# A change to a kernel

A Trainium2 kernel in raw Bass. Each change is traced through the code before it is run; then its result is given, and at the end why.

## The inputs

From the reference program:

~~~python
kernel_name = 'mk_hybrid_d1_jaxref_r8_379b2b'
~~~

The reference program's inputs, by name, type and shape:

~~~text
L0_attn_a_x: float32 [4, 512, 128]
L0_attn_a_Wq: float32 [128, 128]
L0_attn_a_Wk: float32 [128, 128]
L0_attn_a_Wv: float32 [128, 128]
L0_attn_a_Wo: float32 [128, 128]
L0_attn_a_bo: float32 [128]
L0_attn_b_A: float32 [256, 16]
L0_attn_b_Bm: float32 [256, 16]
L0_attn_b_Cm: float32 [16, 256]
L0_attn_b_Dv: float32 [256]
L0_attn_b_W_dt: float32 [256, 1]
L0_attn_b_conv_w: float32 [256, 1, 3]
L0_attn_b_W_in: float32 [512, 128]
L0_attn_b_W_out: float32 [128, 256]
L0_ffn_Wg: float32 [8, 128]
L0_ffn_bg: float32 [8]
L0_ffn_bias: float32 [8]
L0_ffn_W1: float32 [8, 512, 128]
L0_ffn_b1: float32 [8, 512]
L0_ffn_W2: float32 [8, 128, 512]
L0_ffn_b2: float32 [8, 128]
L0_ffn_Ws1: float32 [512, 128]
L0_ffn_bs1: float32 [512]
L0_ffn_Ws2: float32 [128, 512]
L0_ffn_bs2: float32 [128]
~~~

## The kernel

This version passes the check below. Parts that the changes do not touch are left out, as marked.

~~~python
from contextlib import ExitStack
import numpy as np
import concourse.bass as bass
from concourse import mybir
ALU = mybir.AluOpType
ACT = mybir.ActivationFunctionType
AX = mybir.AxisListType
F32 = mybir.dt.float32
F16 = mybir.dt.float16
I32 = mybir.dt.int32
BF16 = mybir.dt.bfloat16
P = 128
D = 128
B = 4
L = 512
TT = L // P
H = 16
HD = D // H
W2 = 64
MAX_AT = 6 * HD
E = 8
X = E + 1
F = 512
C = F // P
N = 16
ED = 256
K = 3
STEP_AT = 32
EPS = 1e-5
NEG_ROOT = 100.0
FFNS = 2
HP = H // 2
PAIRS = B * HP
QUADS = PAIRS // 2
MAX_UNITS = ((0, 1), (2,), (3,))
PROB_UNITS = ((0,), (1,), (2, 3))
PROB_AT = (0, L, 2 * L - P)
PROBS = sum(L - P * j for j in range(TT))
OW = 32
VW = 16
Q = 4
PIECES = 8
PIECE = X * F // PIECES
PRODUCTS = [(0, 0), (1, 0), (0, 1)]
ORDER = [E] + list(range(E))
GATE_PAD = 16
FFN_LINKS = 7
SCAN_LINKS = 9
X_SCALE = 2.0 ** 12
TOP = 2.0 ** 14
EXPONENT = 0x7F800000
TINY = 2.0 ** -60
RING = 3
def ring_order():
    order = [("xn", 0), ("qk", 0), ("v", 0), ("kT", 0, 0), ("qT", 0, 0), ("kT", 0, 1), ("qT", 0, 1)]
    order += [("S", 0, u) for u in range(3)]
    for n in range(PAIRS):
        a, p = divmod(n, HP)
        after = n + 1 < PAIRS
        if after:
            order += [("S", n + 1, 0), ("S", n + 1, 1)]
        order += [("T", n, 0)]
        if after:
            order += [("S", n + 1, 2)]
        order += [("T", n, 1)]
        if n >= 2 and n % 2 == 0:
            order += [("w", n // 2 - 1)]
        order += [("T", n, 2)]
        if a >= 1 and p == 1:
            order += [("at", a - 1)]
        if a >= 1 and p == 2:
            order += [("wo", a - 1)]
        if a + 1 < B:
            order += {0: [("xn", a + 1)], 1: [("qk", a + 1), ("v", a + 1)],
                      5: [("kT", a + 1, 0), ("qT", a + 1, 0)], 6: [("kT", a + 1, 1), ("qT", a + 1, 1)]}.get(p, [])
    return order + [("w", QUADS - 1), ("at", B - 1), ("wo", B - 1)]
TURN = {unit: i for i, unit in enumerate(ring_order())}
NT = 2 * B * L // P + E - 1
ROWS = 17 * 1024
TILES_OF = B * L // P
XG, GT, HT, YT = 4, 3, 3, 4
LAG = 3
S_AT = TILES_OF
ROW_AT = S_AT + NT
BASE_AT = ROW_AT + NT
ONES_AT = BASE_AT + E
MOD_AT = ONES_AT + E
PART_AT = MOD_AT + 1
GRIDS = PART_AT + 3
BANKS = 8
def bank_order():
    order = [("wa",), ("sw",)]
    def of_shared(r, b):
        return [("su", r, b, c) for c in range(C)]
    def of_tiles(r):
        for k in range(NT + LAG):
            if k < NT:
                yield ("tr", r, k)
            if 1 <= k <= NT:
                yield ("up", r, k - 1)
            if k >= LAG:
                yield ("dn", r, k - LAG)
    for i in range(B + 1):
        if i < B:
            order += [("gx", 0, i)]
        if i >= 1:
            order += [("gr", 0, i - 1)] + of_shared(0, i - 1)
        if i < B:
            order += [("gg", 0, i)]
        if i >= 1:
            order += [("rt", 0, i - 1), ("sd", 0, i - 1), ("ba", 0, i - 1)]
    order += of_tiles(0)
    for i in range(B + 2):
        if 1 <= i <= B:
            order += [("y", i - 1, 0), ("y", i - 1, 1)]
        if i < B:
            order += [("sx", i)]
        if i >= 2:
            order += [("gr", 1, i - 2)]
        if i < B:
            order += [("dt", i), ("xs", i, 0), ("xs", i, 1), ("xc", i, 0), ("xc", i, 1)]
        if i >= 2:
            order += of_shared(1, i - 2)
        if 1 <= i <= B:
            order += [("mo", i - 1)]
        if i >= 2:
            order += [("rt", 1, i - 2), ("sd", 1, i - 2), ("ba", 1, i - 2)]
        if 1 <= i <= B:
            order += [("gx", 1, i - 1), ("gg", 1, i - 1)]
    return order + list(of_tiles(1))
AT = {unit: i for i, unit in enumerate(bank_order())}
def bank_of(unit):
    return AT[unit] % BANKS
def count_of(unit):
    return AT[unit] // BANKS + 1
def uses(r, s, of, n):
    return r * len(range(s % of, n, of)) + s // of + 1
def hybrid_block_kernel(nc, x_in, wqkv_in, wo_in, bo_in, w1_in, b1_in, w2_in, b2_in, wg_in, gate_rows_in,
                        a_in, bm_in, cm_in, dv_in, wdt_in, conv_in, win_in, win_rows_in, wout_in, b1e_in, grids_in,
                        counts_in,
                        cos_in, sin_in, ident_dram, neg_eye_in, mask_qk_in, mask_kq_in, out):
    with ExitStack() as ctx:
        def sb(name, shape, dt=F32):
            return ctx.enter_context(nc.sbuf_tensor(name, shape, dt))
        def sem(name):
            return ctx.enter_context(nc.semaphore(name))
        ps = ctx.enter_context(nc.psum_tensor("ps", [P, 8, 512], F32))
# ... lines 148 to 247 left out
        def part(t, at, shape, dt=F32):
            size = int(np.prod(shape)) * (1 if dt == F32 else 2) // (1 if dt == F32 else 4)
            names = " ".join("abcd"[:len(shape)])
            sizes = dict(zip("abcd", shape))
            flat = t[:, at:at + size]
            return (flat if dt == F32 else flat.bitcast(dt)).rearrange(f"p ({names}) -> p {names}", **sizes)
        xf = part(heads_arena, 0, [2, TT, D])
        xnT2 = part(heads_arena, 1024, [2, L])
# ... lines 256 to 287 left out
        rows_dram = nc.dram_tensor("rows_dram", [ROWS, 2 * D], F16, kind="Internal")
        y_dram = nc.dram_tensor("y_dram", [ROWS, D], F32, kind="Internal")
# ... lines 290 to 312 left out
        split_done = sem("split_done")
        q2T_made = sem("q2T_made")
        q2T_ready = sem("q2T_ready")
        pv_cleared = sem("pv_cleared")
        pv_made = sem("pv_made")
# ... lines 318 to 361 left out
        def whole(t):
            return t[:] if not isinstance(t, bass.AP) else t
        def whole_row(t):
            return t.rearrange("p e f -> p (e f)" if len(t.shape) == 3 else "p e c d -> p (e c d)")
        def piece_of(t, piece):
            return whole_row(t)[:, piece * PIECE:(piece + 1) * PIECE]
        PV_BANK = 6
        Q2_BANK = 7
        def slot_of(unit):
            return TURN[unit] % RING
        def bank(unit, k=0):
            return 2 * slot_of(unit) + k
        def filled(unit):
            return TURN[unit] // RING + 1
        def half_bank(n):
            return ps[:, Q2_BANK, (n % 2) * (L // 2):(n % 2 + 1) * (L // 2)].bitcast(BF16)
        @block.sync
        def _(sp):
# ... lines 380 to 397 left out
            def tiles(r):
                def load(s):
                    sp.wait_ge(bank_full[bank_of(("tr", r, s - XG))], count_of(("tr", r, s - XG))) if s >= XG else None
                    row = sp.value_load(tile_row[0:1, s:s + 1], min_val=0, max_val=ROWS - P)
                    sp.dma_start(xg[:, s % XG, :], rows_dram.ap()[bass.ds(row, P), :]).then_inc(xg_loaded[s % XG], 16)
                def store(s):
                    sp.wait_ge(bank_free[bank_of(("dn", r, s))], count_of(("dn", r, s)))
                    row = sp.value_load(tile_row[0:1, s:s + 1], min_val=0, max_val=ROWS - P)
                    sp.dma_start(y_dram.ap()[bass.ds(row, P), :], y_t[:, s % YT, :]).then_inc(y_stored[s % YT], 16)
# ... lines 407 to 423 left out
            def inverse_root(n):
                pool.wait_ge(var_ready, n + 1)
                nc.gpsimd.tensor_tensor(rstd[:], var_eps[:], minus_half[:], ALU.pow).then_inc(rstd_ready, 1)
# ... lines 427 to 443 left out
            def add_bias(a):
                pool.wait_ge(xna_ready, (a + 1) * TT)
                nc.gpsimd.tensor_tensor(x_all[:, a], x_all[:, a], bo[:].unsqueeze(1).broadcast_to([P, TT, D]),
                                        ALU.add).then_inc(bias_added, 1)
            steps = [0]
            def link(ins):
                steps[0] += 1
                ins.then_inc(pool_step, 1)
                pool.wait_ge(pool_step, steps[0])
            def by_head(t):
                return t.rearrange("p t (k h d) -> p t k h d", k=2, h=H)
# ... lines 455 to 462 left out
                    def all_heads(table, part):
                        x = table[:, t, :, part]
                        return x.unsqueeze(2).broadcast_to([P, 2, H, x.shape[2]])
# ... lines 466 to 472 left out
                def q_slot(n):
                    return qt[:, :, :, n * HD:(n + 1) * HD]
                def k_slot(n):
                    return k_tok[:, :, :, n * HD:(n + 1) * HD]
# ... lines 477 to 503 left out
            def next_root():
                inverse_root(norms[0])
                norms[0] += 1
# ... lines 507 to 532 left out
            def scatter(r, b):
                g = r * B + b
                pool.wait_ge(idx_ready, g + 1)
                pool.wait_ge(rows_ready, g + 1)
                for t in range(TT):
                    for k in range(2):
                        nc.gpsimd.indirect_dma_start(rows_dram.ap(), bass.IndirectOffsetOnAxis(ap=idx[:, r, b, t, k:k + 1], axis=0),
                                                     xrow[:, b % 2, t].rearrange("p k d -> p (k d)"), None).then_inc(scattered[b], 16)
            def gather(r, b):
                if b == 0:
                    for q in range(YT):
                        pool.wait_ge(y_stored[q], 16 * (r + 1) * len(range(q, NT, YT)))
                if (r, b) >= (0, 2):
                    pool.wait_ge(combined, r * B + b - 1)
                for k in range(2):
                    for t in range(TT):
                        nc.gpsimd.indirect_dma_start(yg[:, b % 2, k, t, :], None, y_dram.ap(),
                                                     bass.IndirectOffsetOnAxis(ap=idx[:, r, b, t, k:k + 1], axis=0)
                                                     ).then_inc(gathered[b % 2], 16)
            for i in range(B + 1):
                if i < B:
                    next_root()
                if i == 0:
                    bias_table()
                if i < B:
                    split_rows(0, i)
                if i >= 1:
                    scatter(0, i - 1)
            for i in range(B + 2):
                if i < B:
                    gather(0, i)
                    next_root()
                    pool.wait_ge(xsf_ready, TT * (i + 1))
                    nc.gpsimd.tensor_tensor(x_all[:, i], x_all[:, i], xsf[:, i % 2], ALU.add).then_inc(residual_ready, 1)
                if i >= 2:
                    scatter(1, i - 2)
                if 1 <= i <= B:
                    next_root()
                    split_rows(1, i - 1)
            for b in range(B):
                gather(1, b)
        @block.scalar
        def _(act):
            def take(unit):
                act.wait_ge(slot_full[slot_of(unit)], filled(unit))
                return bank(unit)
            def queries_with_max(n):
                act.wait_ge(q2T_made, n + 1)
                nc.scalar.copy(q2T[:, n % 2, :], half_bank(n)).then_inc(q2T_ready, 1)
            def exps(n, u):
                of = take(("T", n, u))
                if u == 0 and n >= 2:
                    act.wait_ge(pv_made, n - 1)
                size = sum(L - P * j for j in PROB_UNITS[u])
                nc.scalar.activation(probs[:, n % 2, :, PROB_AT[u]:PROB_AT[u] + size], ps[:, of:of + 2, 0:size],
                                     ACT.Exp).then_inc(slot_free[slot_of(("T", n, u))], 1)
            def take_weighed(g):
                act.wait_ge(pv_made, 2 * g + 2)
                nc.scalar.copy(weighed[:], ps[:, PV_BANK, :]).then_inc(weighed_ready, 1)
            def pre_tokens(a):
                of = take(("xn", a))
                nc.scalar.copy(xnT[:], ps[:, of, :]).then_inc(slot_free[slot_of(("xn", a))], 1)
            def pre_queries_keys(a):
                of = take(("qk", a))
                nc.scalar.copy(qk_sb[:].rearrange("p t d -> p (t d)"),
                               ps[:, of:of + 2, :].rearrange("p a l -> p (a l)")).then_inc(slot_free[slot_of(("qk", a))], 1)
            def pre_values(a):
                of = take(("v", a))
                nc.scalar.copy(v_tok[:, a % 2, :, :, 0:HD],
                               ps[:, of, :].rearrange("p (t h d) -> p t h d", t=TT, h=H)).then_inc(slot_free[slot_of(("v", a))], 1)
            def pre_keys(a, half):
                of = take(("kT", a, half))
                nc.scalar.copy(kT[:, a % 2, 4 * half:4 * half + 4, :].rearrange("p a l -> p (a l)"),
                               ps[:, of:of + 2, :].rearrange("p a l -> p (a l)").bitcast(BF16)
                               ).then_inc(slot_free[slot_of(("kT", a, half))], 1)
            def post_tokens(a):
                of = take(("at", a))
                nc.scalar.copy(attT[:], ps[:, of, :]).then_inc(slot_free[slot_of(("at", a))], 1)
            def take_high_weights(k, piece):
                raw, parts, scale = ((w1_raw, w1, up_scale), (w2_raw, w2, down_scale))[k]
                if k == 0 and piece == 0:
                    act.wait_ge(scales_ready, 1)
                raw, high = piece_of(raw, piece), piece_of(parts[:, 0], piece)
                nc.scalar.activation(high, raw, ACT.Identity, scale=scale[:]).then_inc(high_ready, 1)
            pre_tokens(0)
            act.wait_ge(pads_set, 5)
            pre_values(0)
            pre_keys(0, 0)
            pre_keys(0, 1)
            for n in range(PAIRS):
                a, p = divmod(n, HP)
                queries_with_max(n)
                exps(n, 0)
                if n >= 2 and n % 2 == 0:
                    take_weighed(n // 2 - 1)
                exps(n, 1)
                exps(n, 2)
                if a >= 1 and p == 1:
                    post_tokens(a - 1)
                if a + 1 < B:
                    if p == 0:
                        pre_tokens(a + 1)
                    if p == 1:
                        pre_queries_keys(a + 1)
                        pre_values(a + 1)
                    if p in (5, 6):
                        pre_keys(a + 1, p - 5)
                if 11 <= n < 27:
                    take_high_weights((n - 11) // PIECES, (n - 11) % PIECES)
            take_weighed(QUADS - 1)
            post_tokens(B - 1)
            def take2(unit):
                act.wait_ge(bank_full[bank_of(unit)], count_of(unit))
                return bank_of(unit)
            of = take2(("wa",))
            nc.scalar.copy(wa[:], ps[0:N, of, 0:1]).then_inc(bank_free[of], 1)
            of = take2(("sw",))
            nc.scalar.copy(step_w[:], ps[:, of, 0:STEP_AT + N]).then_inc(bank_free[of], 1)
            def tokens_T(r, b):
                g = r * B + b
                of = take2(("gx", r, b))
                if g >= 2:
                    act.wait_ge(x16_ready, g - 1)
                nc.scalar.copy(xnT2[:, b % 2, :], ps[:, of, :]).then_inc(bank_free[of], 1)
            def gates(r, b):
                g = r * B + b
                of = take2(("gg", r, b))
                act.wait_ge(pads_set, 6)
                if g >= 2:
                    act.wait_ge(route_ready, g - 1)
                nc.scalar.activation(score[:, b % 2, :, 0:E], ps[:, of, 0:TT * E].rearrange("p (t e) -> p t e", t=TT),
                                     ACT.Sigmoid).then_inc(bank_free[of], 1)
            def shared_hidden(r, b):
                g = r * B + b
                for c in range(C):
                    of = take2(("su", r, b, c))
                    if c == 0 and g >= 1:
                        act.wait_ge(own_low_ready, 2 * g)
                    nc.scalar.activation(hid[:, c, :], ps[:, of, :], ACT.Gelu, bias=b1[:, E * C + c:E * C + c + 1],
                                         scale=up_back[:]).then_inc(bank_free[of], 1)
                    if c % 2 == 1:
                        act.wait_ge(bank_free[of], count_of(("su", r, b, c)))
                        act.wait_ge(bank_free[bank_of(("su", r, b, c - 1))], count_of(("su", r, b, c - 1)))
                        if g >= 1:
                            before = ("sd", (g - 1) // B, (g - 1) % B)
                            act.wait_ge(bank_full[bank_of(before)], count_of(before))
                        two = slice(c - 1, c + 1)
                        nc.scalar.activation(hid16[:, 0, two], hid[:, two], ACT.Identity,
                                             scale=hid_scale[:]).then_inc(own_high_ready, 1)
            def route_T(r, b):
                g = r * B + b
                of = take2(("rt", r, b))
                if g >= 1:
                    before = ("ba", (g - 1) // B, (g - 1) % B)
                    act.wait_ge(bank_full[bank_of(before)], count_of(before))
                nc.scalar.copy(routeT[:], ps[0:X, of, :]).then_inc(bank_free[of], 1)
            def tiles(r):
                for s in range(NT):
                    n = r * NT + s
                    of = take2(("up", r, s))
                    if n >= HT:
                        act.wait_ge(low_t_ready, n - HT + 1)
                    nc.scalar.activation(hid_t[:, n % HT, :], ps[:, of, :], ACT.Gelu, scale=up_back[:]).then_inc(bank_free[of], 1)
                    act.wait_ge(bank_free[of], count_of(("up", r, s)))
                    if n >= HT:
                        before = ("dn", (n - HT) // NT, (n - HT) % NT)
                        act.wait_ge(bank_full[bank_of(before)], count_of(before))
                    nc.scalar.activation(hid16_t[:, n % HT, 0, :], hid_t[:, n % HT, :], ACT.Identity,
                                         scale=hid_scale[:]).then_inc(high_t_ready, 1)
            def scan_first(b):
                of = take2(("sx", b))
                if b >= 2:
                    act.wait_ge(bank_full[bank_of(("xc", b - 2, 1))], count_of(("xc", b - 2, 1)))
                nc.scalar.copy(xsT[:, b % 2, :], ps[:, of, :]).then_inc(bank_free[of], 1)
# ... lines 707 to 722 left out
            def scan_gates(b):
                for c in range(2):
                    act.wait_ge(bank_free[bank_of(("y", b, c))], count_of(("y", b, c)))
                    if b >= 1:
                        act.wait_ge(z_ready, 2 * (b - 1) + c + 1)
                    nc.scalar.activation(gate[:, c, :], y[:, c, :], ACT.Sigmoid).then_inc(gate_ready, 1)
# ... lines 729 to 740 left out
                    scan_first(i)
                if 1 <= i <= B:
                    scan_gates(i - 1)
                if i < B:
                    scan_projected(i)
                if i >= 2:
                    shared_hidden(1, i - 2)
                    route_T(1, i - 2)
                if 1 <= i <= B:
                    tokens_T(1, i - 1)
                    gates(1, i - 1)
            tiles(1)
        @block.tensor
        def _(pe):
            def give(unit):
                if filled(unit) > 1:
                    pe.wait_ge(slot_free[slot_of(unit)], filled(unit) - 1)
                return bank(unit)
            def read_by(unit):
                pe.wait_ge(slot_free[slot_of(unit)], filled(unit))
            def pre_tokens(a):
                to = give(("xn", a))
                for t in range(TT):
                    pe.wait_ge(xna_ready, a * TT + t + 1)
                    mm = pe.transpose(ps[:, to, t * P:(t + 1) * P], xn[:, t, :], ident[:])
                mm.then_inc(slot_full[slot_of(("xn", a))], 1)
            def pre_queries_keys(a):
                to = give(("qk", a))
                read_by(("xn", a))
                for t in range(TT):
                    o = (t % 2) * 2 * D
                    mm = pe.matmul(ps[:, to + t // 2, o:o + 2 * D], xnT[:, t * P:(t + 1) * P], wqkv[:, 0:2 * D],
                                   start=True, stop=True)
                mm.then_inc(slot_full[slot_of(("qk", a))], 1)
            def pre_values(a):
                to = give(("v", a))
                for t in range(TT):
                    mm = pe.matmul(ps[:, to, t * D:(t + 1) * D], xnT[:, t * P:(t + 1) * P],
                                   wqkv[:, 2 * D:3 * D], start=True, stop=True)
                mm.then_inc(slot_full[slot_of(("v", a))], 1)
            def pair_T(to, tok, p):
                for t in range(TT):
                    mm = pe.transpose(to[:, t * P:(t + 1) * P],
                                      tok[:, t, 2 * p:2 * p + 2, :].rearrange("p h w -> p (h w)"), ident16[:])
                return mm
            def pre_T(a, name, half):
                to = give((name, a, half))
                if name == "kT" and half == 0:
                    pe.wait_ge(roped, a + 1)
                four = ps[:, to:to + 2, :].rearrange("p a l -> p (a l)").bitcast(BF16).rearrange("p (a l) -> p a l", a=4)
                for k in range(4):
                    mm = pair_T(four[:, k, :], k_tok[:] if name == "kT" else q_tok[:, a % 2], 4 * half + k)
                mm.then_inc(slot_full[slot_of((name, a, half))], 1)
            def scores(n, u):
                a, p = divmod(n, HP)
                to = give(("S", n, u))
                if u == 0 and p % 4 == 0:
                    read_by(("kT", a, p // 4))
                    read_by(("qT", a, p // 4))
                o = 0
                for t in MAX_UNITS[u]:
                    keys = P * (t + 1)
                    for h in range(2):
                        rows = slice(W2 * h, W2 * h + MAX_AT)
                        pe.matmul(ps[:, to + h, o:o + keys], q1T[rows, a % 2, p, t * P:(t + 1) * P],
                                  kT[rows, a % 2, p, 0:keys], start=True, stop=False)
                    for r in range(2):
                        for h in range(2):
                            rows = slice(W2 * h, W2 * h + W2)
                            mm = pe.matmul(ps[:, to + h, o + keys - P:o + keys], neg_eye[rows, r, :], mask_qk[rows, r, :],
                                           start=False, stop=(r == 1))
                    o += keys
                mm.then_inc(slot_full[slot_of(("S", n, u))], 1)
            def queries_with_max(n):
                a, p = divmod(n, HP)
                pe.wait_ge(split_done, n + 1)
                pair_T(half_bank(n), q_tok[:, a % 2], p).then_inc(q2T_made, 1)
            def scores_T(n, u):
                a, p = divmod(n, HP)
                to = give(("T", n, u))
                if u == 0:
                    pe.wait_ge(q2T_ready, n + 1)
                o = 0
                for j in PROB_UNITS[u]:
                    size = L - P * j
                    for h in range(2):
                        rows = slice(W2 * h, W2 * h + MAX_AT + 2)
                        pe.matmul(ps[:, to + h, o:o + size], kT[rows, a % 2, p, j * P:(j + 1) * P],
                                  q2T[rows, n % 2, j * P:L], start=True, stop=False)
                    for r in range(2):
                        for h in range(2):
                            rows = slice(W2 * h, W2 * h + W2)
                            mm = pe.matmul(ps[:, to + h, o:o + P], neg_eye[rows, r, :], mask_kq[rows, r, :],
                                           start=False, stop=(r == 1))
                    o += size
                mm.then_inc(slot_full[slot_of(("T", n, u))], 1)
            def weigh_values(n):
                a, p = divmod(n, HP)
                if p == 0:
                    read_by(("v", a))
                if n == 0:
                    pe.wait_ge(pv_cleared, 1)
                if n >= 2 and n % 2 == 0:
                    pe.wait_ge(weighed_ready, n // 2)
                read_by(("T", n, 2))
                for u in range(3):
                    at = PROB_AT[u]
                    for j in PROB_UNITS[u]:
                        size = L - P * j
                        for h in range(2):
                            quadrant = OW * (2 * (p % 2) + h)
                            mm = pe.matmul(ps[quadrant:quadrant + VW, PV_BANK, j * P:L], v_tok[:, a % 2, j, 2 * p + h, :],
                                           probs[:, n % 2, h, at:at + size], start=(j == 0), stop=(j == TT - 1))
                        at += size
                mm.then_inc(pv_made, 1)
            def weighed_T(g):
                to = give(("w", g))
                pe.wait_ge(weighed_ready, g + 1)
                for t in range(TT):
                    mm = pe.transpose(ps[:, to, t * P:(t + 1) * P], weighed[:, t * P:(t + 1) * P], ident[:])
                mm.then_inc(slot_full[slot_of(("w", g))], 1)
            def post_tokens(a):
                to = give(("at", a))
                read_by(("w", 4 * a + 3))
                for t in range(TT):
                    mm = pe.transpose(ps[:, to, t * P:(t + 1) * P], att[:, t, :], ident[:])
                mm.then_inc(slot_full[slot_of(("at", a))], 1)
            def project(a):
                to = give(("wo", a))
                read_by(("at", a))
                for t in range(TT):
                    mm = pe.matmul(ps[:, to, t * D:(t + 1) * D], attT[:, t * P:(t + 1) * P], wo[:], start=True, stop=True)
                mm.then_inc(slot_full[slot_of(("wo", a))], 1)
            pe.wait_ge(ident_in, 16)
            pre_tokens(0)
            pe.wait_ge(consts_in, 16 * len(attn_loads))
            pre_queries_keys(0)
            pre_values(0)
            pe.wait_ge(ident16_ready, 1)
            pe.wait_ge(pads_set, 6)
            for half in range(2):
                pre_T(0, "kT", half)
                pre_T(0, "qT", half)
            for u in range(3):
                scores(0, u)
            for n in range(PAIRS):
                a, p = divmod(n, HP)
                after = n + 1 < PAIRS
                if after:
                    scores(n + 1, 0)
                    scores(n + 1, 1)
                queries_with_max(n)
                if n >= 1:
                    weigh_values(n - 1)
                scores_T(n, 0)
                if after:
                    scores(n + 1, 2)
                scores_T(n, 1)
                if n >= 2 and n % 2 == 0:
                    weighed_T(n // 2 - 1)
                scores_T(n, 2)
                if a >= 1 and p == 1:
                    post_tokens(a - 1)
                if a >= 1 and p == 2:
                    project(a - 1)
                if a + 1 < B:
                    if p == 0:
                        pre_tokens(a + 1)
                    if p == 1:
                        pre_queries_keys(a + 1)
                        pre_values(a + 1)
                    if p in (5, 6):
                        pre_T(a + 1, "kT", p - 5)
                        pre_T(a + 1, "qT", p - 5)
            weigh_values(PAIRS - 1)
            weighed_T(QUADS - 1)
            post_tokens(B - 1)
            project(B - 1)
            read_by(("wo", B - 1))
            pe.wait_ge(scan_in, 16 * len(scan_loads))
            pe.wait_ge(ffn_in, 16 * len(ffn_loads))
            pe.wait_ge(low_ready, 2 * PIECES)
            given = [0]
            def give2(unit):
                assert AT[unit] == given[0], unit
                given[0] += 1
                if AT[unit] >= BANKS:
                    pe.wait_ge(bank_free[bank_of(unit)], count_of(unit) - 1)
                return bank_of(unit)
            def read2(unit):
                pe.wait_ge(bank_free[bank_of(unit)], count_of(unit))
            def full(unit, mm):
                mm.then_inc(bank_full[bank_of(unit)], 1)
            to = give2(("wa",))
            for c in range(2):
                mm = pe.matmul(ps[0:N, to, 0:1], a_mat[:, c, :], wdt[:, c:c + 1], start=(c == 0), stop=(c == 1))
            full(("wa",), mm)
            to = give2(("sw",))
            pe.wait_ge(wb_ready, 1)
            for c in range(2):
                mm = pe.matmul(ps[:, to, 0:STEP_AT + N], win_rows[:, c, :], step_inner[:, c, :], start=(c == 0), stop=(c == 1))
            full(("sw",), mm)
            def tokens_T(r, b):
                g = r * B + b
                to = give2(("gx", r, b))
                for t in range(TT):
                    pe.wait_ge(xf_ready, g * TT + t + 1)
                    mm = pe.transpose(ps[:, to, t * P:(t + 1) * P], xf[:, b % 2, t, :], ident[:])
                full(("gx", r, b), mm)
            def gates(r, b):
                to = give2(("gg", r, b))
                read2(("gx", r, b))
                pe.matmul(ps[:, to, 0:TT * E], ones[:], gate_rows[:].rearrange("r t e -> r (t e)"), start=True,
                          stop=False, skip_group_check=True)
                for t in range(TT):
                    mm = pe.matmul(ps[:, to, t * E:(t + 1) * E], xnT2[:, b % 2, t * P:(t + 1) * P], wg[:], start=False,
                                   stop=True, skip_group_check=True)
                full(("gg", r, b), mm)
            def ranks(r, b):
                to = give2(("gr", r, b))
                pe.wait_ge(sel_ready, r * B + b + 1)
                flat = sel[:].rearrange("p t e -> p (t e)")
                pe.matmul(ps[:, to, 0:TT * E], counts[:, 0, :], flat, start=True, stop=False, skip_group_check=True)
                for k in range(TT):
                    mm = pe.matmul(ps[:, to, (k + 1) * E:(TT + 1) * E], counts[:, 1, :], flat[:, 0:(TT - k) * E],
                                   start=False, stop=(k == TT - 1), skip_group_check=True)
                full(("gr", r, b), mm)
            def shared_up(r, b):
                pe.wait_ge(x16_ready, r * B + b + 1)
                for c in range(C):
                    to = give2(("su", r, b, c))
                    for k, (w, v) in enumerate(PRODUCTS):
                        mm = pe.matmul(ps[:, to, :], w1[:, w, E, c * P:(c + 1) * P], x16T[:, b % 2, v, :],
                                       start=(k == 0), stop=(k == 2))
                    full(("su", r, b, c), mm)
            def route_T(r, b):
                to = give2(("rt", r, b))
                pe.wait_ge(route_ready, r * B + b + 1)
                for t in range(TT):
                    mm = pe.transpose(ps[0:X, to, t * P:(t + 1) * P], route[:, t, :], ident[:])
                full(("rt", r, b), mm)
# ... lines 982 to 993 left out
            def bias_outputs(r, b):
                to = give2(("ba", r, b))
                read2(("rt", r, b))
                for t in range(TT):
                    mm = pe.matmul(ps[:, to, t * D:(t + 1) * D], routeT[:, t * P:(t + 1) * P], b2[:], start=True, stop=True)
                full(("ba", r, b), mm)
# ... lines 1000 to 1003 left out
                def turn(s):
                    to = give2(("tr", r, s))
                    pe.wait_ge(xg_loaded[s % XG], 16 * uses(r, s, XG, NT))
                    half = ps[:, to, 0:P].bitcast(F16)
                    for v in range(2):
                        mm = pe.transpose(half[:, v * P:(v + 1) * P], xg[:, s % XG, v * D:(v + 1) * D], ident_f16[:])
                    full(("tr", r, s), mm)
# ... lines 1011 to 1040 left out
            def scan_first(b):
                to = give2(("sx", b))
                for t in range(TT):
                    pe.wait_ge(xsf_ready, b * TT + t + 1)
                    mm = pe.transpose(ps[:, to, t * P:(t + 1) * P], xsf[:, b % 2, t, :], ident[:])
                full(("sx", b), mm)
# ... lines 1047 to 1059 left out
            def scan_outputs(b):
                pe.wait_ge(state_ready, b + 1)
                for c in range(2):
                    to = give2(("y", b, c))
                    mm = pe.matmul(ps[:, to, :], cm[:, c * P:(c + 1) * P], state[:, b % 2, :], start=True, stop=True)
                    full(("y", b, c), mm)
# ... lines 1066 to 1108 left out
        def _(dve):
            class Links:
                def __init__(self, semaphore):
                    self.semaphore, self.n = semaphore, 0
                def __call__(self, ins):
                    self.n += 1
                    ins.then_inc(self.semaphore, 1)
                    dve.wait_ge(self.semaphore, self.n)
# ... lines 1117 to 1119 left out
            def take(unit):
                dve.wait_ge(slot_full[slot_of(unit)], filled(unit))
                return bank(unit)
            def norm_stats(src, link):
                for t in range(TT):
                    ins = nc.vector.bn_stats(stats[:, t, :], src[:, t, :])
                link(ins)
                mean_e, sq_e, mean_o, sq_o = (stats[:, :, i] for i in (1, 2, 4, 5))
                nc.vector.tensor_tensor(mean_sum[:], mean_e, mean_o, ALU.add)
                nc.vector.tensor_tensor(mean_dif[:], mean_e, mean_o, ALU.subtract)
                link(nc.vector.scalar_tensor_tensor(sq_sum[:], sq_e, D * EPS, sq_o, ALU.add, ALU.add))
                nc.vector.tensor_scalar(mean[:], mean_sum[:], 0.5, None, ALU.mult)
                link(nc.vector.scalar_tensor_tensor(mean_dif[:], mean_dif[:], 0.25, mean_dif[:], ALU.mult, ALU.mult))
                nc.vector.scalar_tensor_tensor(var_eps[:], sq_sum[:], 1.0 / D, mean_dif[:], ALU.mult,
                                               ALU.add).then_inc(var_ready, 1)
            def norm_apply(n, src, to, ready):
                dve.wait_ge(rstd_ready, n + 1)
                for t in range(TT):
                    nc.vector.tensor_scalar(to[:, t, :], src[:, t, :], mean[:, t:t + 1], rstd[:, t:t + 1],
                                            ALU.subtract, ALU.mult).then_inc(ready, 1)
# ... lines 1140 to 1146 left out
                    def all_heads(table, part):
                        x = table[:, t, :, part]
                        return x.unsqueeze(2).broadcast_to([P, 2, H, x.shape[2]])
# ... lines 1150 to 1157 left out
                def q_slot(n):
                    return q_tok[:, 0, :, :, n * HD:(n + 1) * HD]
                def k_slot(n):
                    return k_tok[:, :, :, n * HD:(n + 1) * HD]
# ... lines 1162 to 1175 left out
            def pre_queries(a, half):
                of = take(("qT", a, half))
                nc.vector.tensor_copy(q1T[:, a % 2, 4 * half:4 * half + 4, :].rearrange("p a l -> p (a l)"),
                                      ps[:, of:of + 2, :].rearrange("p a l -> p (a l)").bitcast(BF16)
                                      ).then_inc(slot_free[slot_of(("qT", a, half))], 1)
            def row_max(n, u):
                p = n % HP
                of, o = take(("S", n, u)), 0
                for t in MAX_UNITS[u]:
                    keys = P * (t + 1)
                    ins = nc.vector.tensor_reduce(row_maxima[:, t, 2 * p:2 * p + 2], ps[:, of:of + 2, o:o + keys],
                                                  AX.X, ALU.max)
                    o += keys
                ins.then_inc(slot_free[slot_of(("S", n, u))], 1)
            def split_max(n):
                a, p = divmod(n, HP)
                heads = slice(2 * p, 2 * p + 2)
                for u in range(3):
                    dve.wait_ge(slot_free[slot_of(("S", n, u))], filled(("S", n, u)))
                core_link(nc.vector.tensor_copy(q_tok[:, a % 2, :, heads, MAX_AT], row_maxima[:, :, heads]))
                core_link(nc.vector.tensor_tensor(max_rest[:], row_maxima[:, :, heads],
                                                  q_tok[:, a % 2, :, heads, MAX_AT], ALU.subtract))
                nc.vector.tensor_copy(q_tok[:, a % 2, :, heads, MAX_AT + 1], max_rest[:]).then_inc(split_done, 1)
            def divide(g):
                a, q = divmod(g, 4)
                of = take(("w", g))
                if q == 0 and a >= 1:
                    dve.wait_ge(slot_full[slot_of(("at", a - 1))], filled(("at", a - 1)))
                sums = ps[:, of, :].rearrange("p (t h w) -> p t h w", t=TT, h=Q)
                core_link(nc.vector.reciprocal(rec[:], sums[:, :, :, HD]))
                nc.vector.tensor_tensor(att[:, :, Q * q * HD:Q * (q + 1) * HD].rearrange("p t (h d) -> p t h d", h=Q),
                                        sums[:, :, :, 0:HD], rec[:].unsqueeze(3).broadcast_to([P, TT, Q, HD]),
                                        ALU.mult).then_inc(slot_free[slot_of(("w", g))], 1)
            def attention_post(a):
                of = take(("wo", a))
                dve.wait_ge(bias_added, a + 1)
                nc.vector.tensor_tensor(x_all[:, a].rearrange("p t d -> p (t d)"), ps[:, of, :],
                                        x_all[:, a].rearrange("p t d -> p (t d)"),
                                        ALU.add).then_inc(slot_free[slot_of(("wo", a))], 1)
            steps = [0]
            def prep(ins):
                steps[0] += 1
                ins.then_inc(prep_step, 1)
                dve.wait_ge(prep_step, steps[0])
            def find_tops(k, piece):
                n = k * PIECES + piece
                if n == 0:
                    dve.wait_ge(ffn_in, 16 * len(ffn_loads))
                nc.vector.tensor_reduce(tops_part[:, n:n + 1], piece_of((w1_raw, w2_raw)[k], piece), AX.X, ALU.max,
                                        apply_absolute_value=True).then_inc(tops_part_ready, 1)
            def join_tops():
                dve.wait_ge(tops_part_ready, 2 * PIECES)
                nc.vector.tensor_reduce(tops[:, 0:2], tops_part[:].rearrange("p (k n) -> p k n", k=2), AX.X, ALU.max)
                nc.vector.tensor_reduce(tops[:, 2:3], b1[:], AX.X, ALU.max,
                                        apply_absolute_value=True).then_inc(tops_found, 1)
            def take_low_weights(k, piece):
                raw, parts, scale = ((w1_raw, w1, up_scale), (w2_raw, w2, down_scale))[k]
                raw, high, low = (piece_of(t, piece) for t in (raw, parts[:, 0], parts[:, 1]))
                dve.wait_ge(high_ready, k * PIECES + piece + 1)
                nc.vector.scalar_tensor_tensor(low, raw, scale[:], high, ALU.mult,
                                               ALU.subtract).then_inc(low_ready, 1)
            def set_scales():
                dve.wait_ge(bounds_ready, 1)
                prep(nc.vector.scalar_tensor_tensor(bounds[:, 3:4], bounds[:, 0:1], float(D), bounds[:, 2:3],
                                                    ALU.mult, ALU.add))
                prep(nc.vector.tensor_scalar(bounds[:], bounds[:], TINY, None, ALU.max))
                prep(nc.vector.tensor_scalar(powers[:].bitcast(I32), bounds[:].bitcast(I32), EXPONENT, None,
                                             ALU.bitwise_and))
                prep(nc.vector.reciprocal(inverses[:], powers[:]))
                nc.vector.tensor_scalar(up_scale[:], inverses[:, 0:1], TOP, None, ALU.mult)
                nc.vector.tensor_scalar(down_scale[:], inverses[:, 1:2], TOP, None, ALU.mult)
                nc.vector.tensor_scalar(hid_scale[:], inverses[:, 3:4], TOP, None, ALU.mult)
                nc.vector.tensor_scalar(up_back[:], powers[:, 0:1], 1.0 / (TOP * X_SCALE), None, ALU.mult)
                prep(nc.vector.tensor_scalar(back_root[:], powers[:, 1:2], 1.0 / (TOP * TOP), None, ALU.mult))
                nc.vector.tensor_tensor(down_back[:], back_root[:], powers[:, 3:4], ALU.mult).then_inc(scales_ready, 1)
            def scan_weights():
                dve.wait_ge(scan_in, 16 * len(scan_loads))
                dve.wait_ge(pads_set, 6)
                for c in range(2):
                    ins = nc.vector.tensor_scalar(step_inner[:, c, 0:N], bm[:, c, :], wdt[:, c:c + 1], None, ALU.mult)
                ins.then_inc(wb_ready, 1)
            nc.vector.memset(ps[:, PV_BANK, :], 0.0).then_inc(pv_cleared, 1)
            dve.wait_ge(x_loaded[0], 16)
            norm_stats(x_all[:, 0], pre_link)
            dve.wait_ge(ident_in, 16)
            nc.vector.tensor_copy(ident_f16[:], ident[:])
            nc.vector.tensor_copy(ident16[:], ident[:]).then_inc(ident16_ready, 1)
            norm_apply(0, x_all[:, 0], xn, xna_ready)
            dve.wait_ge(consts_in, 16 * len(attn_loads))
            dve.wait_ge(pads_set, 3)
            rope_first()
            dve.wait_ge(x_loaded[1], 16)
            norm_stats(x_all[:, 1], pre_link)
            pre_queries(0, 0)
            pre_queries(0, 1)
            for u in range(3):
                row_max(0, u)
            split_max(0)
            for n in range(PAIRS):
                a, p = divmod(n, HP)
                if p == 0 and a + 1 < B:
                    norm_apply(a + 1, x_all[:, a + 1], xn, xna_ready)
                if n + 1 < PAIRS:
                    for u in range(3):
                        row_max(n + 1, u)
                    split_max(n + 1)
                if n >= 2 and n % 2 == 0:
                    divide(n // 2 - 1)
                if a >= 1 and p == 2:
                    attention_post(a - 1)
                if a + 1 < B and p in (5, 6):
                    pre_queries(a + 1, p - 5)
                if p == HP - 1 and a + 2 < B:
                    dve.wait_ge(x_loaded[a + 2], 16)
                    norm_stats(x_all[:, a + 2], pre_link)
                if n < 8:
                    find_tops(2 * n // PIECES, 2 * n % PIECES)
                    find_tops((2 * n + 1) // PIECES, (2 * n + 1) % PIECES)
                if n == 7:
                    join_tops()
                if n == 10:
                    set_scales()
                if 12 <= n < 28:
                    take_low_weights((n - 12) // PIECES, (n - 12) % PIECES)
                if n == 28:
                    scan_weights()
            divide(QUADS - 1)
            attention_post(B - 1)
            def take2(unit):
                dve.wait_ge(bank_full[bank_of(unit)], count_of(unit))
                return bank_of(unit)
            norms = [B]
            def next_apply(src, to, ready):
                norm_apply(norms[0], src, to, ready)
                norms[0] += 1
            def tokens(r, b):
                g = r * B + b
                if g >= 2:
                    before = ("gx", (g - 2) // B, (g - 2) % B)
                    dve.wait_ge(bank_full[bank_of(before)], count_of(before))
                    dve.wait_ge(rows_ready, g - 1)
                next_apply(x_all[:, b], xf[:, b % 2], xf_ready)
            def tokens_split(r, b):
                g = r * B + b
                dve.wait_ge(bank_free[bank_of(("gx", r, b))], count_of(("gx", r, b)))
                if g >= 2:
                    before = ("su", (g - 2) // B, (g - 2) % B, C - 1)
                    dve.wait_ge(bank_full[bank_of(before)], count_of(before))
                post_link(nc.vector.tensor_scalar(x16T[:, b % 2, 0, :], xnT2[:, b % 2, :], X_SCALE, None, ALU.mult))
                nc.vector.scalar_tensor_tensor(x16T[:, b % 2, 1, :], xnT2[:, b % 2, :], X_SCALE, x16T[:, b % 2, 0, :],
                                               ALU.mult, ALU.subtract).then_inc(x16_ready, 1)
            def choose(r, b):
                g = r * B + b
                sc = score[:, b % 2]
                dve.wait_ge(bank_free[bank_of(("gg", r, b))], count_of(("gg", r, b)))
                for t in range(TT):
                    ins = nc.vector.max(best[:, t, :], sc[:, t, :])
                post_link(ins)
                post_link(nc.vector.tensor_copy(taken[:, :, 0:2], best[:, :, 0:2]))
                nc.vector.memset(spacer[:], 0.0)
                for t in range(TT):
                    ins = nc.vector.match_replace(left[:, t, :], taken[:, t, :], sc[:, t, :], -2.0)
                post_link(ins)
                if g >= 1:
                    for name in ("gr", "rt"):
                        before = (name, (g - 1) // B, (g - 1) % B)
                        dve.wait_ge(bank_full[bank_of(before)], count_of(before))
                nc.vector.tensor_scalar(sel[:], left[:, :, 0:E], -1.5, None, ALU.is_lt).then_inc(sel_ready, 1)
                dve.wait_ge(sel_ready, g + 1)
                nc.vector.tensor_tensor(route[:, :, 0:E], sc[:, :, 0:E], sel[:], ALU.mult).then_inc(route_ready, 1)
                dve.wait_ge(route_ready, g + 1)
            def place(r, b):
                g = r * B + b
                if b == 0:
                    post_link(nc.vector.tensor_copy(filled_rows[:], grids[:, BASE_AT:BASE_AT + E]))
                of = take2(("gr", r, b))
                earlier = ps[:, of, 0:(TT + 1) * E].rearrange("p (t e) -> p t e", e=E)
                post_link(nc.vector.tensor_tensor(rows_of[:], earlier[:, 0:TT], filled_rows[:].unsqueeze(1).broadcast_to([P, TT, E]),
                                                  ALU.add))
                nc.vector.tensor_tensor(filled_rows[:], earlier[:, TT], filled_rows[:], ALU.add).then_inc(bank_free[of], 1)
                post_link(nc.vector.tensor_tensor(rows_of[:], rows_of[:], sel[:], ALU.mult))
                nc.vector.tensor_reduce(two_rows[:, :, 1], rows_of[:], AX.X, ALU.max)
# ... lines 1358 to 1384 left out
            def shared_low(r, b):
                g = r * B + b
                for half in range(2):
                    two = slice(2 * half, 2 * half + 2)
                    dve.wait_ge(own_high_ready, g * 2 + half + 1)
                    nc.vector.scalar_tensor_tensor(hid16[:, 1, two], hid[:, two], hid_scale[:], hid16[:, 0, two], ALU.mult,
                                                   ALU.subtract).then_inc(own_low_ready, 1)
# ... lines 1392 to 1409 left out
                def low(s):
                    n = r * NT + s
                    dve.wait_ge(high_t_ready, n + 1)
                    nc.vector.scalar_tensor_tensor(hid16_t[:, n % HT, 1, :], hid_t[:, n % HT, :], hid_scale[:],
                                                   hid16_t[:, n % HT, 0, :], ALU.mult, ALU.subtract).then_inc(low_t_ready, 1)
                def results(s):
                    of = take2(("dn", r, s))
                    if r * NT + s >= YT:
                        if s >= YT or r == 1:
                            dve.wait_ge(y_stored[s % YT], 16 * (uses(r, s, YT, NT) - 1))
                    nc.vector.tensor_copy(y_t[:, s % YT, :], ps[:, of, 0:D]).then_inc(bank_free[of], 1)
# ... lines 1421 to 1438 left out
            def scan_apply(b):
                if b >= 2:
                    dve.wait_ge(residual_ready, b - 1)
                    dve.wait_ge(bank_full[bank_of(("sx", b - 2))], count_of(("sx", b - 2)))
                next_apply(x_all[:, b], xsf[:, b % 2], xsf_ready)
# ... lines 1444 to 1479 left out
            def scan_z(b):
                for c in range(2):
                    dve.wait_ge(gate_ready, b * 2 + c + 1)
                    post_link(nc.vector.tensor_tensor(diff[:, c, :], diff[:, c, :], gate[:, c, :], ALU.mult))
                    if b >= 1:
                        dve.wait_ge(bank_full[bank_of(("mo", b - 1))], count_of(("mo", b - 1)))
                    nc.vector.tensor_tensor(z[:, c, :], diff[:, c, :], y[:, c, :], ALU.add).then_inc(z_ready, 1)
            def scan_add(b):
                of = take2(("mo", b))
                dve.wait_ge(residual_ready, b + 1)
                x_flat = x_all[:, b].rearrange("p t d -> p (t d)")
                nc.vector.tensor_tensor(x_flat, ps[:, of, :], x_flat, ALU.add).then_inc(bank_free[of], 1)
                dve.wait_ge(bank_free[of], count_of(("mo", b)))
# ... lines 1493 to 1540 left out
def shape_constants():
# ... lines 1542 to 1546 left out
    def table(a):
        a = np.broadcast_to(a.reshape(TT, P, 1, HD), (TT, P, 2, HD)) * scale
        return a.transpose(1, 0, 2, 3).astype(np.float32)
    def halves(a):
        return np.tile(a.reshape(2, W2, P).transpose(1, 0, 2), (2, 1, 1)).astype(mybir.dt.np(BF16))
# ... lines 1552 to 1567 left out
def kernel(**inputs):
# ... lines 1569 to 1575 left out
    arrays = {
# ... lines 1577 to 1595 left out
        "b1e": np.tile(a["L0_ffn_b1"], (3, 1)),
# ... lines 1597 to 1600 left out
    for name, v in arrays.items():
        v = np.ascontiguousarray(v)
        given[f"in_{name}"] = v
        args.append(nc.dram_tensor(f"in_{name}", v.shape, mybir.dt.from_np(v.dtype), kind="ExternalInput").ap())
    out = nc.dram_tensor("out_x", (B, L, D), F32, kind="ExternalOutput").ap()
# ... lines 1606 to 1609 left out
~~~

## The check

Each version is built for the chip and then run in the instruction-level simulator with its race detector on. The run must end, and the outputs must be finite and agree with the reference within bounds. A version can fail by a data race, a semaphore race, a deadlock, NaN or inf, wrong values, a read of memory that it has not written, or a refusal by the build. The simulator fills memory that was never written with NaN and refuses most reads of bytes that still belong to an earlier tile.

## Change 1, to the kernel above

~~~diff
--- before.py
+++ after.py
@@ -53,19 +53,18 @@
 RING = 3
 def ring_order():
     order = [("xn", 0), ("qk", 0), ("v", 0), ("kT", 0, 0), ("qT", 0, 0), ("kT", 0, 1), ("qT", 0, 1)]
-    order += [("S", 0, u) for u in range(3)]
+    order += [("S", n, u) for n in range(2) for u in range(3)]
     for n in range(PAIRS):
         a, p = divmod(n, HP)
-        after = n + 1 < PAIRS
-        if after:
-            order += [("S", n + 1, 0), ("S", n + 1, 1)]
+        ahead = n + 2 < PAIRS
+        order += [("S", n + 2, 0)] if ahead else []
         order += [("T", n, 0)]
-        if after:
-            order += [("S", n + 1, 2)]
+        order += [("S", n + 2, 1)] if ahead else []
         order += [("T", n, 1)]
+        order += [("S", n + 2, 2)] if ahead else []
+        order += [("T", n, 2)]
         if n >= 2 and n % 2 == 0:
             order += [("w", n // 2 - 1)]
-        order += [("T", n, 2)]
         if a >= 1 and p == 1:
             order += [("at", a - 1)]
         if a >= 1 and p == 2:
@@ -619,9 +618,11 @@
             pre_values(0)
             pre_keys(0, 0)
             pre_keys(0, 1)
+            queries_with_max(0)
             for n in range(PAIRS):
                 a, p = divmod(n, HP)
-                queries_with_max(n)
+                if n + 1 < PAIRS:
+                    queries_with_max(n + 1)
                 exps(n, 0)
                 if n >= 2 and n % 2 == 0:
                     take_weighed(n // 2 - 1)
@@ -881,24 +882,28 @@
             for half in range(2):
                 pre_T(0, "kT", half)
                 pre_T(0, "qT", half)
-            for u in range(3):
-                scores(0, u)
+            for n in range(2):
+                for u in range(3):
+                    scores(n, u)
+            queries_with_max(0)
             for n in range(PAIRS):
                 a, p = divmod(n, HP)
-                after = n + 1 < PAIRS
-                if after:
-                    scores(n + 1, 0)
-                    scores(n + 1, 1)
-                queries_with_max(n)
+                ahead = n + 2 < PAIRS
+                if ahead:
+                    scores(n + 2, 0)
+                if n + 1 < PAIRS:
+                    queries_with_max(n + 1)
+                scores_T(n, 0)
+                if ahead:
+                    scores(n + 2, 1)
                 if n >= 1:
                     weigh_values(n - 1)
-                scores_T(n, 0)
-                if after:
-                    scores(n + 1, 2)
                 scores_T(n, 1)
+                if ahead:
+                    scores(n + 2, 2)
+                scores_T(n, 2)
                 if n >= 2 and n % 2 == 0:
                     weighed_T(n // 2 - 1)
-                scores_T(n, 2)
                 if a >= 1 and p == 1:
                     post_tokens(a - 1)
                 if a >= 1 and p == 2:
@@ -1268,17 +1273,18 @@
             norm_stats(x_all[:, 1], pre_link)
             pre_queries(0, 0)
             pre_queries(0, 1)
-            for u in range(3):
-                row_max(0, u)
-            split_max(0)
+            for n in range(2):
+                for u in range(3):
+                    row_max(n, u)
+                split_max(n)
             for n in range(PAIRS):
                 a, p = divmod(n, HP)
                 if p == 0 and a + 1 < B:
                     norm_apply(a + 1, x_all[:, a + 1], xn, xna_ready)
-                if n + 1 < PAIRS:
+                if n + 2 < PAIRS:
                     for u in range(3):
-                        row_max(n + 1, u)
-                    split_max(n + 1)
+                        row_max(n + 2, u)
+                    split_max(n + 2)
                 if n >= 2 and n % 2 == 0:
                     divide(n // 2 - 1)
                 if a >= 1 and p == 2:
~~~

### Trace

1. Hunks in order.
- `ring_order`: units ("S", n+2, u) interleave with ("T", n, u); ("w") moves behind ("T", n, 2). Touches `TURN`, PSUM banks 0–5, `slot_full`, `slot_free`.
- ScalarE: `queries_with_max(0)` before the loop, `queries_with_max(n + 1)` inside. Touches `q2T[:, n % 2]`, `half_bank` in bank 7 (`Q2_BANK`), `q2T_made`, `q2T_ready`.
- TensorE: `scores` two pairs ahead, `queries_with_max` one ahead, `weigh_values(n - 1)` after `scores(n + 2, 1)`, `weighed_T` after `scores_T(n, 2)`. Touches banks 6 and 7, `split_done`, `pv_made`, `weighed_ready`.
- VectorE: `row_max` and `split_max` two pairs ahead. Touches `row_maxima`, `q_tok`, `split_done`.

2. Does TensorE follow the ring? Before the loop the turns are xn 0, qk 1, v 2, kT/qT 3–6, S(0,·) 7–9, S(1,·) 10–12. Trip 0 takes S(2,0) 13, T(0,0) 14, S(2,1) 15, T(0,1) 16, S(2,2) 17, T(0,2) 18, xn(1) 19. TensorE issues that same sequence. Trip 2 ends T(2,2), w(0), matching `scores_T(n, 2)` then `weighed_T`. Trips 30 and 31 hold only T units (and w(14)) on both sides. Each `give` waits for the unit three turns back, so the slot counts line up.

3. Are keys ready for the earlier scores? `scores(8, 0)` (a=1, p=0) is now issued in trip 6, first thing, with `read_by(("kT", 1, 0))` and `read_by(("qT", 1, 0))`. Those units are made at the end of trip 5 (`p in (5, 6)`), and copied by `pre_keys(1, 0)` and `pre_queries(1, 0)` in trip 5 of their engines. The half-1 units of trip 6 are first needed by `scores(12, 0)` in trip 10. The `read_by` lines order these reads.

4. Can the engines wait in a cycle? ScalarE trip n: needs `q2T_made >= n + 2`, which TensorE gives in trip n before `scores_T(n, 0)`; that needs `split_done >= n + 2`, given by VectorE in trip n−1 after S(n+1, 2) of TensorE trip n−1. `exps(n, 0)` needs `pv_made >= n - 1`, from `weigh_values(n - 2)` in TensorE trip n−1. At n=2, `take_weighed(0)` needs `pv_made >= 2`, from `weigh_values(1)` in TensorE trip 2. TensorE reaches it through S(4,0), T(2,0), S(4,1), whose slots were held by T(1,2)-era units and are released by `exps(1, ·)`, `pre_queries_keys(1)`, `pre_values(1)` and `row_max(4, 0)`, none of which depends on `take_weighed(0)`. T(2,2) waits for T(2,1)'s predecessor S(4,1) and the like, released by VectorE `row_max`. `divide(0)` follows `split_max(4)` and needs w(0), which needs only `weighed_ready >= 1` and the release of T(2,1), both ahead on ScalarE. No cycle shows in these trips.

5. Bank 7. The writer is `pair_T(half_bank(n), q_tok[:, a % 2], p).then_inc(q2T_made, 1)`, guarded only by `pe.wait_ge(split_done, n + 1)`. The reader is `nc.scalar.copy(q2T[:, n % 2, :], half_bank(n)).then_inc(q2T_ready, 1)`. `half_bank(0)` is fp32 columns 0–255 of bank 7 and `half_bank(1)` columns 256–511, both on all 128 partitions. In the passing code TensorE issued `queries_with_max(n)`, then `scores_T(n, 0)` with `pe.wait_ge(q2T_ready, n + 1)`, and only a trip later `queries_with_max(n + 1)`, so every copy had finished before the next write to bank 7.

6. The new order by hand. TensorE: `queries_with_max(0)` raises `q2T_made` to 1; then trip 0 issues `scores(2, 0)`, `queries_with_max(1)`, and only afterwards `scores_T(0, 0)` with its wait `q2T_ready >= 1`. ScalarE's copy of half 0 starts once `q2T_made >= 1`. Does anything between hold TensorE's write of half 1 behind that copy? `scores(2, 0)` waits for the release of S(1,0) (turn 10) by `row_max(1, 0)`. `queries_with_max(1)` waits `split_done >= 2`, from `split_max(1)`. Both are VectorE events, and VectorE's lines up to `split_max(1)` never wait on `q2T_ready` nor on any ScalarE instruction after the copy; T(0,0), the first later ScalarE release, is not yet made. So the ScalarE read of bank 7 columns 0–255 and the TensorE write of columns 256–511 are unordered. The Trainium skill, "PSUM — Partial Sum Buffer", states that two engines on one bank and quadrant at once collide even on disjoint columns, and that the guard must be by bank, not by address. This pair is a bank conflict.

7. Later trips of bank 7. In trip n ≥ 1 TensorE writes `half_bank(n + 1)`; the last copy out of bank 7 is copy n, awaited only afterwards at `scores_T(n, 0)`. The slot chain helps: S(n+2, 0) at trip 1 (turn 20) waits for S(2,2) (turn 17), while T(0,2) (turn 18) waited for S(2,1) and S(2,2) itself waited for T(0,0), released by `exps(0, 0)`. ScalarE issues copy 1 before `exps(0, 0)`, and the same page calls ScalarE's queue strict FIFO; the activation's increment fires on its own completion, which the Trainium skill does not state to cover the earlier copy's reads. Copy n−1, on the same bytes, is covered by `q2T_ready >= n` in trip n−1. The plain gap is the one at start-up.

8. `q2T[:, (n + 1) % 2]` is overwritten by ScalarE in trip n; its last readers are `scores_T(n - 1, ·)`. The copy waits `q2T_made >= n + 2`, raised by a transpose issued after those matmuls; the Trainium skill, "TensorE: Matmul & The Clock Gate", states that matmuls end in program order. That wait is the guard.

9. `row_maxima` columns `2p:2p+2` are written and read on VectorE with the `slot_free` waits of `split_max`, unchanged per pair. `split_max(8)` in trip 6 writes `q_tok[:, 1, :, 0:2, MAX_AT]`; `pre_T(1, "qT", 0)` read those heads in trip 5, and S(8,·) came later on TensorE. `pre_T(1, "qT", 1)` at the end of trip 6 reads heads 8–15, disjoint from heads 0–1. `split_max(9)` in trip 7 touches heads 2–3. The `rope` writes are left out and are not judged.

10. Bank 6. `weigh_values(2)` waits `weighed_ready >= 1`; `take_weighed(1)` waits `pv_made >= 4`. `take_weighed(g + 1)` overwrites `weighed`, read by `weighed_T(g)` in trip 2g+2; `pv_made >= 2g + 4` comes from trip 2g+4, later on TensorE. `probs` keeps `read_by(("T", n, 2))` and the `pv_made` wait. These lines hold.

11. Weighing. Ring order, key readiness, `q2T`, `probs` and bank 6 are each ordered by a named wait, and no deadlock was found. The first fault is step 6: the copy from `half_bank(0)` and the transposes into `half_bank(1)` share bank 7 with no semaphore path between them, on every schedule, before trip 0's first T unit. The bytes are disjoint and ScalarE will often finish early, which leaves some chance that it goes unreported. The forecast is a PSUM bank conflict reported as a data race.

Verdict before the run: it fails with a data race (chance of passing: 27 in 100).

### Result

The version failed with a data race.

~~~text
PsumBankConflict: PSUM bank conflict (core 0): PE WRITE(ps) and the earlier Activation READ(ps) both use PSUM bank 7, partitions 0-31, and nothing orders them: the earlier instruction is Activation instruction #5 and engine PE is only synchronized with Activation instructions through #4.
Prior Instruction I-3107 : ACT TensorCopy wait:S[q2T_made]>=1 out=[dt.bfloat16@q2T_set:[[1024, 128], [1, 512]]] in=[dt.bfloat16@ps_set+7168:[[8192, 128], [1, 512]]]  update:S[q2T_ready]++1
Current Instruction I-4403 :  PE Matmult wait:S[split_done]>=2 out=[dt.bfloat16@ps_set+7680:[[8192, 128], [1, 128]]] in=[dt.bfloat16@ident16_set:[[128, 128], [1, 128]], dt.bfloat16@q_tok_set+128:[[8192, 128], [1, 128]]] start_tensor_calc=True stop_tensor_calc=True is_transpose=True tile_size=(128, 128) tile_position=(0, 0) 
~~~

## Trying a fix

Step 6 found this fault. PE's I-4403, waiting only for `split_done` >= 2, writes `half_bank(1)` while Activation's I-3107, the copy of `half_bank(0)` that raises `q2T_ready`, may still read bank 7. The writer gets a wait for the preceding copy's count, for every pair, which also covers step 7's later trips.

~~~diff
--- before.py
+++ after.py
@@ -816,4 +816,6 @@
                 a, p = divmod(n, HP)
                 pe.wait_ge(split_done, n + 1)
+                if n >= 1:
+                    pe.wait_ge(q2T_ready, n)
                 pair_T(half_bank(n), q_tok[:, a % 2], p).then_inc(q2T_made, 1)
             def scores_T(n, u):
~~~

Before writing half n of bank 7, TensorE now waits until copy n-1 has completed. The new risk is a deadlock: in trip n the wait needs copy n, which ScalarE issues in trip n-1 once `q2T_made` reaches n+1, and everything ahead of it comes from TensorE's earlier trips. So no cycle forms. The traced ring, `q2T`, `probs` and bank 6 orderings remain; the left-out rope waits are the main uncertainty. Chance of passing: 88 in 100.

The patched version passed the check.

The patched version passed, which confirms that no deadlock follows from the new wait; it was not run on a chip. The wait cures the fault and keeps the pipeline two pairs ahead. One phrase is false: "everything ahead of it comes from TensorE's earlier trips". In ScalarE's trip 11 `take_high_weights` waits for `scales_ready`, which VectorE's `set_scales` raises after a wait for `bounds_ready`. The lines that raise `bounds_ready` are left out, so for that part only the pass shows that no cycle forms.

## Why change 1 failed

Two engines in one PSUM bank and quadrant must be ordered, whatever the columns; the Trainium skill, "PSUM — Partial Sum Buffer", gives this rule.

Before the change `pe.wait_ge(q2T_ready, n + 1)` in `scores_T(n, 0)` came ahead of `queries_with_max(n + 1)`, and the change moved the write in front of it.

On a chip an overlap would raise `PSUM_COLLISION` and give the copy wrong data, by that page.

The trace in hindsight. The forecast was right: step 6 named the reported pair. Step 4 is false at "S(4,0), T(2,0), S(4,1), whose slots were … released by `exps(1, ·)`, `pre_queries_keys(1)`, `pre_values(1)` and `row_max(4, 0)`": these are turns 28, 29, 30, waiting on turns 25, 26, 27, so `exps(1, 2)`, `pre_queries_keys(1)`, `pre_values(1)`; `row_max(4, 0)` frees the slot that T(2,1), turn 31, takes. What that step says of T(2,2) and w(0) holds: turn 33 waits on S(4,1), turn 30, and turn 34 waits on T(2,1), turn 31. The result settles step 11's doubt about disjoint bytes: the conflict is reported. Step 7's later trips ran only in the patched version, with the added wait in place, so the slot chain alone was not tested. Step 9 left `rope` unjudged, and the patched version's pass showed no fault there.

To carry over. When a PSUM access is moved earlier, check that a wait, direct or through a chain of semaphores, still orders it against every access that another engine makes to the same bank and quadrant. Here that was the wait on the copy's completion semaphore, which has to come before the write to the other half. Disjoint columns of one bank and quadrant give no protection.
